# A change to a kernel

A Trainium2 kernel in Tile. Each change is traced through the code before it is run; then its result is given, and at the end why.

## The inputs

From the reference program:

~~~python
kernel_name = 'mk_macaron_d2_jaxref_r4_8c5c6d'
~~~

The reference program's inputs, by name, type and shape:

~~~text
L0_attn_x: float32 [8, 512, 256]
L0_attn_wq: float32 [256, 256]
L0_attn_wk: float32 [256, 256]
L0_attn_wv: float32 [256, 256]
L0_attn_in_proj_w: float32 [768, 256]
L0_attn_in_proj_b: float32 [768]
L0_attn_out_w: float32 [256, 256]
L0_attn_out_b: float32 [256]
L0_ffn_Wg: float32 [256, 8]
L0_ffn_W1: float32 [8, 256, 1024]
L0_ffn_b1: float32 [8, 1024]
L0_ffn_W2: float32 [8, 1024, 256]
L0_ffn_b2: float32 [8, 256]
L1_attn_w_q: float32 [16, 256, 64]
L1_attn_w_k: float32 [16, 256, 64]
L1_attn_w_v: float32 [16, 256, 64]
L1_attn_w_o: float32 [1024, 256]
L1_ffn_gate_w: float32 [16, 256]
L1_ffn_w1: float32 [16, 256, 128]
L1_ffn_w2: float32 [16, 128, 256]
L1_ffn_w3: float32 [16, 256, 128]
L1_ffn_ws1: float32 [256, 256]
L1_ffn_ws2: float32 [256, 256]
L1_ffn_ws3: float32 [256, 256]
~~~

## The kernel

This version passes the check below. Parts that the changes do not touch are left out, as marked.

~~~python
from contextlib import ExitStack
import numpy as np
import concourse.bass as bass
import concourse.tile as tile
from concourse import mybir
from concourse.masks import make_identity
F32 = mybir.dt.float32
BF16 = mybir.dt.bfloat16
I32 = mybir.dt.int32
AF = mybir.ActivationFunctionType
ALU = mybir.AluOpType
AX = mybir.AxisListType
PSUM = bass.MemoryType.PSUM
DRAM = bass.MemoryType.DRAM
P = 128
B, S, D = 8, 512, 256
NT = B * S
TT = NT // P
DC = D // P
QT = S // P
# ... lines 21 to 23 left out
ST = K0 // P
FC = FF // P
H0, HD0 = 16, 16
NEG = -1.0e30
# ... lines 28 to 30 left out
CH = 512
def bc(ap, axis, n):
    shape = list(ap.shape)
    shape.insert(axis, n)
    return ap.unsqueeze(axis).to_broadcast(shape)
class Kernel:
    def __init__(self, ctx, tc, w):
        self.tc, self.nc, self.w = tc, tc.nc, w
        nc = self.nc
        self.const = const = ctx.enter_context(tc.tile_pool(name="const", bufs=1))
# ... lines 41 to 46 left out
        self.ident = const.tile([P, P], F32, name="ident")
# ... lines 48 to 66 left out
        nc.gpsimd.iota(iota_i, pattern=[[1, P]], base=0, channel_multiplier=0)
        self.iota = const.tile([P, P], F32, name="iota")
        nc.vector.tensor_copy(self.iota, iota_i)
        tok_i = const.tile([P, TT], I32, name="tok_i")
        nc.gpsimd.iota(tok_i, pattern=[[P, TT]], base=0, channel_multiplier=1)
# ... lines 72 to 80 left out
        mv = pool.tile([P, TT, 2], F32, name="mv")
        rstd = pool.tile([P, TT], F32, name="rstd")
        G = 8
# ... lines 84 to 103 left out
        mv, rstd = stats
# ... lines 105 to 111 left out
            tp = psum.tile([P, CH], F32, name="tp", tag=tag, bufs=bufs)
# ... lines 113 to 115 left out
    def evict(self, out, in_, n):
        if n % 2:
            self.nc.scalar.copy(out, in_)
        else:
            self.nc.vector.tensor_copy(out, in_)
# ... lines 121 to 123 left out
    def _ffn0(self, ctx, n):
# ... lines 125 to 127 left out
        psum = ctx.enter_context(tc.tile_pool(name=f"f0p_{n}", bufs=2, space=PSUM))
# ... lines 129 to 142 left out
        with tc.tile_pool(name=f"f0ln_{n}", bufs=3) as lnp:
# ... lines 144 to 146 left out
                xn = lnp.tile([P, QT, D], F32, name="xn")
                xnT = lnp.tile([P, DC, CH], F32, name="xnT")
# ... lines 149 to 160 left out
        rt = ctx.enter_context(tc.tile_pool(name=f"f0r_{n}", bufs=1))
        shape = [P, E0, TT]
# ... lines 163 to 182 left out
            pp = psum.tile([P, 2, E0 * TT], F32, name="pp", tag="rt", bufs=1)
# ... lines 184 to 216 left out
        rows = rt.tile([P, E0, TT, 2 * ST], F32, name="rows")
# ... lines 218 to 223 left out
        for e in range(E0):
            nc.vector.tensor_tensor(
                rows[:, e, :, 0:ST], hot[:, e * TT : e * TT + TT, :], bc(self.tokid, 2, ST), ALU.mult
            )
        nc.vector.tensor_tensor(two, hot, bc(s.rearrange("p e t -> p (e t)"), 2, ST), ALU.mult)
        idx = pool.tile([P, E0, ST], I32, name="idx")
        gate = pool.tile([P, E0, ST], F32, name="gate")
        act = ctx.enter_context(tc.tile_pool(name=f"f0a_{n}", bufs=2))
        def indices(e):
            ps = psum.tile([P, 2 * ST], F32, name="psI", tag="psI", bufs=1)
            for tb in range(TT // 8):
                hot_lo = act.tile([P, 8, P], F32, name="hot_lo")
                nc.vector.tensor_tensor(
                    hot_lo, bc(lo[:, e, tb * 8 : tb * 8 + 8], 2, P), bc(self.iota, 1, 8), ALU.is_equal
                )
                for i in range(8):
                    t = tb * 8 + i
                    nc.tensor.matmul(
                        ps, lhsT=hot_lo[:, i, :], rhs=rows[:, e, t, :],
# ... lines 243 to 245 left out
            nc.vector.tensor_scalar(gate[:, e, :], ps[:, ST : 2 * ST], 0.5, None, ALU.mult)
        def gather(e):
            exT = act.tile([P, DC, K0], F32, name="exT")
            for h in range(ST // QT):
                ex = act.tile([P, QT, D], F32, name="ex", bufs=3)
                for i in range(QT):
                    st = h * QT + i
                    nc.gpsimd.indirect_dma_start(
                        out=ex[:, i, :], out_offset=None, in_=xn_d[:, :],
                        in_offset=bass.IndirectOffsetOnAxis(ap=idx[:, e, st : st + 1], axis=0),
                        bounds_check=NT - 1, oob_is_err=True,
                    )
                for c in range(DC):
                    tp = psum.tile([P, CH], F32, name="tp", tag="tp")
                    for i in range(QT):
                        nc.tensor.transpose(tp[:, i * P : i * P + P], ex[:, i, c * P : c * P + P], self.ident)
                    nc.vector.tensor_copy(exT[:, c, h * CH : h * CH + CH], tp)
            return exT
# ... lines 264 to 269 left out
        def expert(e, exT, w1, w2):
            for h in range(K0 // CH):
                hid = act.tile([P, FC, CH], F32, name="hid")
                for f in range(FC):
                    hp = psum.tile([P, CH], F32, name="hp", tag="h")
                    for c in range(DC):
                        nc.tensor.matmul(
                            hp, lhsT=w1[:, c, f * P : f * P + P], rhs=exT[:, c, h * CH : h * CH + CH],
                            start=(c == 0), stop=(c == DC - 1),
                        )
                    nc.scalar.activation(hid[:, f, :], hp, AF.Gelu, bias=b1[:, e, f : f + 1])
                for i in range(QT):
                    st = h * QT + i
                    op = psum.tile([P, D], F32, name="op", tag="o")
# ... lines 284 to 289 left out
                    ob = act.tile([P, D], F32, name="ob", bufs=4)
                    nc.vector.tensor_scalar(ob, op, gate[:, e, st : st + 1], None, ALU.mult)
                    nc.gpsimd.indirect_dma_start(
                        out=acc_d[:, :],
                        out_offset=bass.IndirectOffsetOnAxis(ap=idx[:, e, st : st + 1], axis=0),
                        in_=ob, in_offset=None,
                        bounds_check=NT - 1, oob_is_err=True, compute_op=ALU.add,
                    )
        wts = weights(0)
        indices(0)
        exT = gather(0)
        for e in range(E0):
            if e + 1 < E0:
                w_next = weights(e + 1)
                indices(e + 1)
                ex_next = gather(e + 1)
            expert(e, exT, *wts)
            if e + 1 < E0:
                wts, exT = w_next, ex_next
# ... lines 309 to 345 stand in the diff
    def _attn0(self, ctx):
        nc, tc, w = self.nc, self.tc, self.w
        pool = ctx.enter_context(tc.tile_pool(name="a0", bufs=1))
        work = ctx.enter_context(tc.tile_pool(name="a0w", bufs=2))
# ... lines 350 to 355 stand in the diff
            return t
        first = [load(x, D) for x in ("wqT", "wkT", "wvT")]
        cos = pool.tile([P, S], F32, name="cos_sb")
# ... lines 359 to 380 stand in the diff
            out=mask[:, S - P :], in_=mask[:, S - P :], compare_op=ALU.is_ge, fill=NEG,
            base=0, pattern=[[-1, P]], channel_multiplier=1,
        )
        maskT = pool.tile([P, P], F32, name="maskT")
        nc.gpsimd.memset(maskT, 0.0)
        nc.gpsimd.affine_select(
            out=maskT, in_=maskT, compare_op=ALU.is_ge, fill=NEG,
# ... lines 388 to 556 stand in the diff
                    t = b * QT + i
                    yp = psum.tile([P, D], F32, name="yp", tag="m", bufs=1)
                    for c in range(DC):
                        nc.tensor.matmul(
                            yp, lhsT=seq[b]["oT", i][:, c, :], rhs=wo[:, c, :], start=(c == 0), stop=(c == DC - 1)
                        )
# ... lines 563 to 603 stand in the diff
    def _attn1(self, ctx):
        nc, tc, w = self.nc, self.tc, self.w
        pool = ctx.enter_context(tc.tile_pool(name="a1", bufs=1))
        work = ctx.enter_context(tc.tile_pool(name="a1w", bufs=2))
        psum = ctx.enter_context(tc.tile_pool(name="a1p", bufs=1, space=PSUM))
        HK = H1 * DK1
        NC = HK // P
        N = B * NC
        def load(name):
            t = pool.tile([P, DC, HK], F32, name=f"{name}_sb")
            nc.sync.dma_start(out=t, in_=w[name].rearrange("(c p) o -> p c o", p=P))
            return t
        wv, wq, wk = load("w_v"), load("w_q"), load("w_k")
        wo = pool.tile([P, NC, D], F32, name="w_o_sb")
        nc.sync.dma_start(out=wo, in_=w["w_o"].rearrange("(c p) d -> p c d", p=P))
        stats = self.ln_stats(pool)
        seq, chunk = {}, {}
        def prepare(b):
            st = seq[b] = {"z": []}
            def norm(c):
                def run():
                    mv, rstd = stats
                    if c == 0:
                        st["xn"] = work.tile([P, QT, D], F32, name="xn")
                        st["xnT"] = work.tile([P, DC, CH], F32, name="xnT")
                        for i in range(QT):
                            t = b * QT + i
                            nc.vector.tensor_scalar(
                                st["xn"][:, i, :], self.x[:, t, :], mv[:, t, 0:1], rstd[:, t : t + 1],
                                ALU.subtract, ALU.mult,
                            )
                        rows = self.x[:, b * QT : b * QT + QT, :]
                        nc.gpsimd.tensor_tensor(rows, rows, st["xn"], ALU.add)
                    tp = psum.tile([P, CH], F32, name="tpn", tag="m", bufs=3)
                    for i in range(QT):
                        nc.tensor.transpose(
                            tp[:, i * P : i * P + P], st["xn"][:, i, c * P : c * P + P], self.ident
                        )
                    self.evict(st["xnT"][:, c, :], tp, c)
                return run
            def value(i, h):
                def run():
                    if i == 0 and h == 0:
                        st["v"] = work.tile([P, QT, HK], F32, name="v")
                    pp = psum.tile([P, CH], F32, name="pv", tag="m", bufs=3)
                    for k in range(DC):
                        nc.tensor.matmul(
                            pp, lhsT=st["xnT"][:, k, i * P : i * P + P], rhs=wv[:, k, h * CH : h * CH + CH],
                            start=(k == 0), stop=(k == DC - 1),
                        )
                    nc.vector.tensor_copy(st["v"][:, i, h * CH : h * CH + CH], pp)
                return run
            return [norm(c) for c in range(DC)] + [
                value(i, h) for i in range(QT) for h in range(HK // CH)
            ]
        def heads(n):
            b, c = divmod(n, NC)
            ch = chunk[n] = {}
            def side(a):
                def run():
                    pp = psum.tile([P, CH], F32, name="pq", tag="m", bufs=3)
                    for k in range(DC):
                        nc.tensor.matmul(
                            pp, lhsT=(wq, wk)[a][:, k, c * P : c * P + P], rhs=seq[b]["xnT"][:, k, :],
                            start=(k == 0), stop=(k == DC - 1),
                        )
                    t = ch[a] = work.tile([P, CH], F32, name=f"qk{a}", bufs=3)
                    if a == 0:
                        nc.scalar.mul(t, pp, 1.0 / DK1**0.5)
                    else:
                        nc.vector.tensor_copy(t, pp)
                return run
            return [side(0), side(1)]
        def scores(g):
            n, half = divmod(g, 2)
            ch, q, k = chunk[n], chunk[n][0], chunk[n][1]
            if half == 0:
                ch["sums"] = work.tile([P, QT, 2], F32, name="sums", bufs=3)
            sps = []
            for i in range(2):
                qt = 2 * half + i
                sp = psum.tile([P, 2, CH], F32, name="sp", tag="s", bufs=2)
                sps.append(sp)
                for j in range(2):
                    r = slice(DK1 * j, DK1 * j + DK1)
                    nc.tensor.matmul(
                        sp[:, j, :], lhsT=q[r, qt * P : qt * P + P], rhs=k[r, :], start=True, stop=True
                    )
            for i, sp in enumerate(sps):
                qt = 2 * half + i
                nmax = work.tile([P, 2], F32, name="nmax", bufs=4)
                nc.vector.tensor_reduce(nmax, sp, AX.X, ALU.max, negate=True)
                ex = ch["ex", qt] = work.tile([P, 2, CH], F32, name="ex", bufs=4)
                for j in range(2):
                    nc.scalar.activation(
                        ex[:, j, :], sp[:, j, :], AF.Exp,
                        bias=nmax[:, j : j + 1], accum_out=ch["sums"][:, qt, j : j + 1],
                    )
        def turn(n, qt):
            ch = chunk[n]
            if qt == 0:
                ch["eT"] = work.tile([P, 2, QT, CH], F32, name="eT")
            for j in range(2):
                tp = psum.tile([P, QT, P], F32, name="tp", tag="m", bufs=3)
                for k in range(QT):
                    nc.tensor.transpose(tp[:, k, :], ch["ex", qt][:, j, k * P : k * P + P], self.ident)
                self.evict(ch["eT"][:, j, :, qt * P : qt * P + P], tp, j)
        def products(n):
            b, c = divmod(n, NC)
            ch = chunk[n]
            def run():
                zp = psum.tile([P, CH], F32, name="zp", tag="z", bufs=1)
                for k in range(QT):
                    for j in range(2):
                        at = (2 * c + j) * DK1
                        nc.tensor.matmul(
                            zp[DK1 * j : DK1 * j + DK1, :], lhsT=seq[b]["v"][:, k, at : at + DK1],
                            rhs=ch["eT"][:, j, k, :], start=(k == 0), stop=(k == QT - 1),
                        )
                rec = work.tile([P, QT, 2], F32, name="rec", bufs=3)
                nc.vector.reciprocal(rec, ch["sums"])
                wide = work.tile([P, QT, 2, DK1], F32, name="wide")
                nc.gpsimd.tensor_copy(wide, bc(rec, 3, DK1))
                ch["wide"], ch["zp"] = wide, zp
            def scale():
                rp = psum.tile([P, CH], F32, name="rp", tag="m", bufs=3)
                for qt in range(QT):
                    nc.tensor.transpose(
                        rp[:, qt * P : qt * P + P], ch["wide"][:, qt].rearrange("p h d -> p (h d)"), self.ident
                    )
                rs = work.tile([P, CH], F32, name="rs")
                nc.scalar.copy(rs, rp)
                zn = work.tile([P, CH], F32, name="zn", bufs=10)
                nc.vector.tensor_tensor(zn, ch["zp"], rs, ALU.mult)
                seq[b]["z"].append(zn)
            return [run, scale]
        def project(b):
            def out(i):
                def run():
                    t = b * QT + i
                    yp = psum.tile([P, D], F32, name="yp", tag="m", bufs=3)
                    for c in range(NC):
                        nc.tensor.matmul(
                            yp, lhsT=seq[b]["z"][c][:, i * P : i * P + P], rhs=wo[:, c, :],
                            start=(c == 0), stop=(c == NC - 1),
                        )
                    nc.vector.tensor_tensor(self.x[:, t, :], self.x[:, t, :], yp, ALU.add)
                return run
            return [out(i) for i in range(QT)]
        with tc.manual_schedule(engines={mybir.EngineType.PE}):
# ... lines 754 to 791 left out
        shape = [P, TT, n]
        left = pool.tile(shape, F32, name=f"left{n}")
# ... lines 794 to 813 left out
    def _ffn1(self, ctx, n, out):
        nc, tc, w = self.nc, self.tc, self.w
        pool = ctx.enter_context(tc.tile_pool(name=f"f1_{n}", bufs=1))
        work = ctx.enter_context(tc.tile_pool(name=f"f1w_{n}", bufs=2))
        psum = ctx.enter_context(tc.tile_pool(name=f"f1p_{n}", bufs=1, space=PSUM))
# ... lines 819 to 835 left out
        stats = self.ln_stats(pool)
        xnT = [pool.tile([P, DC, CH], F32, name=f"xnT{g}") for g in range(NT // CH)]
        lg = psum.tile([P, TT, E1], F32, name="lg", tag="lg")
        for g in range(NT // CH):
            xn = work.tile([P, QT, D], F32, name="xn")
# ... lines 841 to 849 left out
        nc.vector.tensor_reduce(m, lg, AX.X, ALU.max)
        nc.vector.tensor_tensor(coef, lg, bc(m, 2, E1), ALU.subtract)
        nc.scalar.activation(coef, coef, AF.Exp)
        m = pool.tile([P, TT], F32, name="m", bufs=2)
        nc.vector.tensor_reduce(m, coef, AX.X, ALU.add)
        nc.vector.reciprocal(m, m)
        nc.vector.tensor_tensor(coef, coef, bc(m, 2, E1), ALU.mult)
# ... lines 857 to 859 left out
        nc.vector.tensor_reduce(best.rearrange("p t g -> p (t g)"), grouped, AX.X, ALU.max)
        gmask = self.topk(pool, best, N_GROUPS, TOPK_GROUPS)
        masked = pool.tile([P, TT, E1], F32, name="masked")
        nc.vector.tensor_tensor(
            masked.rearrange("p t (g j) -> p (t g) j", g=N_GROUPS), grouped,
            bc(gmask.rearrange("p t g -> p (t g)"), 2, GS), ALU.mult,
        )
        sel = self.topk(pool, masked, E1, TOPK)
        nc.vector.scalar_tensor_tensor(coef, coef, 0.5, sel, ALU.mult, ALU.mult)
        def hidden(g, wa, wb):
            hs = []
            for wt in (wa, wb):
                hp = psum.tile([P, CH], F32, name="hp", tag="h", bufs=4)
                for c in range(DC):
                    nc.tensor.matmul(hp, lhsT=wt[:, c, :], rhs=xnT[g][:, c, :], start=(c == 0), stop=(c == DC - 1))
                hs.append(hp)
            sg = work.tile([P, CH], F32, name="sg")
            nc.scalar.activation(sg, hs[0], AF.Silu)
            a = work.tile([P, CH], F32, name="a", bufs=4)
            nc.vector.tensor_tensor(a, sg, hs[1], ALU.mult)
            return a
        def outputs(g, a, rhs, e):
            for i in range(QT):
                t = g * QT + i
                yp = psum.tile([P, D], F32, name="yp", tag="y", bufs=3)
                for c, (at, wt) in enumerate(zip(a, rhs)):
                    nc.tensor.matmul(
                        yp, lhsT=at[:, i * P : i * P + P], rhs=wt, start=(c == 0), stop=(c == len(a) - 1)
                    )
                nc.vector.scalar_tensor_tensor(
                    self.x[:, t, :], yp, 0.5 if e is None else coef[:, t, e : e + 1], self.x[:, t, :],
                    ALU.mult, ALU.add,
                )
        out_rows = None if out is None else out.rearrange("(t p) d -> p t d", p=P)
        pending = None
        for g in range(NT // CH):
            jobs = [None, *range(E1)]
            for e in jobs:
                if e is None:
                    cols = [slice(c * P, c * P + P) for c in range(SC)]
# ... lines 900 to 904 left out
                if pending is not None:
                    outputs(*pending)
                    if out is not None and pending[0] != g:
                        self.store(out_rows, pending[0])
                pending = nxt
        outputs(*pending)
        if out is not None:
            self.store(out_rows, pending[0])
    def store(self, rows, g):
        ts = slice(g * QT, g * QT + QT)
        self.nc.sync.dma_start(out=rows[:, ts, :], in_=self.x[:, ts, :])
def tile_kernel(tc, w, out):
    with ExitStack() as ctx:
        k = Kernel(ctx, tc, w)
        k.ffn0(0)
        k.attn0()
        k.ffn0(1)
        k.ffn1(0)
        k.attn1()
        k.ffn1(1, out)
def rope_tables():
    i = np.arange(D // 2, dtype=np.float32)
    theta = np.power(np.float32(10000.0), np.float32(-2.0) * (i - np.float32(1.0)) / np.float32(D))
    ang = np.arange(S, dtype=np.float32)[:, None] * theta.astype(np.float32)[None, :]
    return np.ascontiguousarray(np.cos(ang).T), np.ascontiguousarray(np.sin(ang).T)
# ... lines 930 to 943 stand in the diff
        "W1": i["L0_ffn_W1"],
        "b1": i["L0_ffn_b1"].reshape(E0 * FC, P).T,
        "W2": i["L0_ffn_W2"],
        "b2": i["L0_ffn_b2"],
        "wqT": i["L0_attn_wq"][perm].T,
        "wkT": i["L0_attn_wk"][perm].T,
# ... lines 950 to 960 stand in the diff
        "w_k": i["L1_attn_w_k"].transpose(1, 0, 2).reshape(D, H1 * DK1),
        "w_v": i["L1_attn_w_v"].transpose(1, 0, 2).reshape(D, H1 * DK1),
        "w_o": i["L1_attn_w_o"],
        "gate_wT": i["L1_ffn_gate_w"].T,
        "w1": i["L1_ffn_w1"],
        "w3": i["L1_ffn_w3"],
        "w2": i["L1_ffn_w2"],
        "ws1": i["L1_ffn_ws1"],
        "ws3": i["L1_ffn_ws3"],
        "ws2": i["L1_ffn_ws2"],
    }
def program(arrays, body):
    import concourse.bacc as bacc
    nc = bacc.Bacc("TRN2", target_bir_lowering=False, num_devices=1)
    w = {
        name: nc.dram_tensor(f"in_{name}", a.shape, mybir.dt.from_np(a.dtype), kind="ExternalInput").ap()
        for name, a in arrays.items()
    }
# ... lines 979 to 982 left out
def kernel(**inputs):
    from concourse.bass_utils import run_bass_kernel_spmd
    arrays = {k: np.ascontiguousarray(v) for k, v in layouts({k: np.asarray(v) for k, v in inputs.items()}).items()}
    nc = program(arrays, tile_kernel)
    r = run_bass_kernel_spmd(nc, [{f"in_{k}": v for k, v in arrays.items()}], core_ids=[0])
    return r.results[0]["out_0"].reshape(B, S, D)
~~~

## The check

Each version is built for the chip and then run in the instruction-level simulator with its race detector on. The run must end, and the outputs must be finite and agree with the reference within bounds. A version can fail by a data race, a semaphore race, a deadlock, NaN or inf, wrong values, a read of memory that it has not written, or a refusal by the build. The simulator fills memory that was never written with NaN and refuses most reads of bytes that still belong to an earlier tile. Tile gives a tile its slot at its first write; tiles of one tag take their slots in the order in which the code first writes them, while other ready work may be reordered; a deadlock over slots is found when the kernel is built. The race detector takes semaphore waits and drains, with what follows from them, as order. Queue order serves between TensorE's matmuls and transposes, except in the row-tile case below; on another engine it does not order a compute instruction's write after an earlier compute instruction's read, whatever the distance. It also counts as data races, when nothing orders them, two engines on one PSUM bank and 32-partition quadrant, reads included; two matmuls from different row tiles of one tiling mode into one bank and quadrant; and two Pool instructions in which different Q7 cores both read or both write the same 16 partitions, the cores being counted from each operand's start partition. A wait on an engine's compute instruction covers its earlier compute instructions. Most reads of SBUF or PSUM bytes last written under another tensor's name are refused, padding included.

## Change 1, to the kernel above

~~~diff
--- before.py
+++ after.py
@@ -309,37 +309,6 @@
         for g in range(4):
             ts = slice(g * 8, g * 8 + 8)
             nc.sync.dma_start(out=self.x[:, ts, :], in_=acc_rows[:, ts, :])
-    def attend(self, units, epool, psum):
-        nc = self.nc
-        def products(n, nk, ex, values, done):
-            for j in range(2):
-                tp = psum.tile([P, CH], F32, name="tp", tag="m", bufs=3)
-                for k in range(nk):
-                    nc.tensor.transpose(tp[:, k * P : k * P + P], ex[:, j, k * P : k * P + P], self.ident)
-                exT = epool.tile([P, CH], F32, name="eT", bufs=4)
-                self.evict(exT[:, : nk * P], tp[:, : nk * P], n + j)
-                for k in range(nk):
-                    out, v = values(j, k)
-                    nc.tensor.matmul(
-                        out, lhsT=exT[:, k * P : k * P + P], rhs=v, start=(k == 0), stop=(k == nk - 1)
-                    )
-            done()
-        pending = None
-        for n, (scores, nk, sums, values, done) in enumerate(units):
-            sp = psum.tile([P, 2, CH], F32, name="sp", tag="s", bufs=2)
-            scores(sp)
-            nmax = epool.tile([P, 2], F32, name="nmax", bufs=4)
-            nc.vector.tensor_reduce(nmax, sp[:, :, : nk * P], AX.X, ALU.max, negate=True)
-            ex = epool.tile([P, 2, CH], F32, name="ex", bufs=3)
-            for j in range(2):
-                nc.scalar.activation(
-                    ex[:, j, : nk * P], sp[:, j, : nk * P], AF.Exp,
-                    bias=nmax[:, j : j + 1], accum_out=sums[:, j : j + 1],
-                )
-            if pending is not None:
-                products(*pending)
-            pending = (n, nk, ex, values, done)
-        products(*pending)
     def attn0(self):
         with ExitStack() as ctx:
             self._attn0(ctx)
@@ -350,6 +319,8 @@
         psum = ctx.enter_context(tc.tile_pool(name="a0p", bufs=1, space=PSUM))
         NC = H0 // 4
         N = B * NC
+        G = N * QT
+        LEAD = 6
         def load(name, cols):
             t = pool.tile([P, DC, cols], F32, name=f"{name}_sb")
             nc.sync.dma_start(out=t, in_=w[name].rearrange("(c p) o -> p c o", p=P))
@@ -359,22 +330,16 @@
         nc.sync.dma_start(out=cos, in_=w["cosT"])
         sin = pool.tile([P, S], F32, name="sin_sb")
         nc.sync.dma_start(out=sin, in_=w["sinT"])
-        second = [load(x, NC * P) for x in ("wqiT", "wkiT")]
-        bqk = pool.tile([P, 2, NC], F32, name="bqk_sb")
+        second = [load(x, D) for x in ("wqiT", "wkiT")]
+        bqk = pool.tile([P, 2, DC], F32, name="bqk_sb")
         nc.sync.dma_start(out=bqk, in_=w["bqk"].rearrange("p (a c) -> p a c", a=2))
         wvi = load("wviT", D)
         wo = load("owT", D)
-        bv = pool.tile([P, D], F32, name="bv_sb")
-        nc.sync.dma_start(out=bv, in_=w["bv"].to_broadcast([P, D]))
+        bv = pool.tile([P, DC], F32, name="bv_sb")
+        nc.sync.dma_start(out=bv, in_=w["bv"])
         bo = pool.tile([P, D], F32, name="bo_sb")
         nc.sync.dma_start(out=bo, in_=w["bo"].to_broadcast([P, D]))
         nc.vector.tensor_scalar(bqk[:, 0, :], bqk[:, 0, :], 1.0 / HD0**0.5, None, ALU.mult)
-        lane = pool.tile([P, 1], I32, name="lane")
-        nc.gpsimd.iota(lane, pattern=[[0, 1]], base=0, channel_multiplier=1)
-        nc.vector.tensor_scalar(lane, lane, 31, None, ALU.bitwise_and)
-        unit_row = pool.tile([P, 1], F32, name="unit_row")
-        nc.vector.tensor_scalar(unit_row, lane, float(HD0), None, ALU.is_equal)
-        nc.vector.tensor_scalar(bqk[:, 1, :], bqk[:, 1, :], unit_row, None, ALU.add)
         mask = pool.tile([P, S], F32, name="mask")
         nc.gpsimd.memset(mask, 0.0)
         nc.gpsimd.affine_select(
@@ -388,169 +353,126 @@
             base=0, pattern=[[1, P]], channel_multiplier=-1,
         )
         tops = []
-        for i in range(2):
+        for i in range(3):
             t = pool.tile([P, QT, 4, 32], F32, name=f"top{i}")
             nc.gpsimd.memset(t, 0.0)
             tops.append(t)
+        wide = []
+        for i in range(6):
+            q = pool.tile([P, CH], F32, name=f"wideq{i}")
+            nc.gpsimd.memset(q, 0.0)
+            k = pool.tile([P, CH], F32, name=f"widek{i}")
+            nc.gpsimd.memset(k, 1.0)
+            wide.append((q, k))
+        bvw = pool.tile([P, DC, P], F32, name="bvw")
+        nc.vector.tensor_copy(bvw, bc(bv, 2, P))
+        bp = psum.tile([P, D], F32, name="bp", tag="m", bufs=1)
+        for c in range(DC):
+            nc.tensor.matmul(bp, lhsT=bvw[:, c, :], rhs=wo[:, c, :], start=(c == 0), stop=(c == DC - 1))
+        nc.vector.tensor_tensor(bo, bo, bp, ALU.add)
         stats = self.ln_stats(pool)
         seq, chunk = {}, {}
-        def prepare(b):
-            st = seq[b] = {}
-            def norm(c):
+        def normal(b):
+            def run():
+                mv, rstd = stats
+                st = seq[b] = {}
+                xn = st["xn"] = work.tile([P, QT, D], F32, name="xn", bufs=1)
+                st["xnT"] = work.tile([P, DC, CH], F32, name="xnT")
+                for i in range(QT):
+                    t = b * QT + i
+                    nc.vector.tensor_scalar(
+                        xn[:, i, :], self.x[:, t, :], mv[:, t, 0:1], rstd[:, t : t + 1],
+                        ALU.subtract, ALU.mult,
+                    )
+                rows = self.x[:, b * QT : b * QT + QT, :]
+                nc.gpsimd.tensor_tensor(rows, rows, bc(bo, 1, QT), ALU.add)
+            return run
+        def turned(b, c):
+            def run():
+                st = seq[b]
+                tp = psum.tile([P, CH], F32, name="tp", tag="m", bufs=1)
+                for i in range(QT):
+                    nc.tensor.transpose(
+                        tp[:, i * P : i * P + P], st["xn"][:, i, c * P : c * P + P], self.ident
+                    )
+                nc.scalar.copy(st["xnT"][:, c, :], tp)
+            return run
+        def rope(b, n):
+            def half(c, k):
                 def run():
-                    mv, rstd = stats
-                    if c == 0:
-                        st["xn"] = work.tile([P, QT, D], F32, name="xn")
-                        st["xnT"] = work.tile([P, DC, CH], F32, name="xnT")
-                        for i in range(QT):
-                            t = b * QT + i
-                            nc.vector.tensor_scalar(
-                                st["xn"][:, i, :], self.x[:, t, :], mv[:, t, 0:1], rstd[:, t : t + 1],
-                                ALU.subtract, ALU.mult,
-                            )
-                        rows = self.x[:, b * QT : b * QT + QT, :]
-                        nc.gpsimd.tensor_tensor(rows, rows, bc(bo, 1, QT), ALU.add)
-                    tp = psum.tile([P, CH], F32, name="tp", tag="m", bufs=1)
-                    for i in range(QT):
-                        nc.tensor.transpose(
-                            tp[:, i * P : i * P + P], st["xn"][:, i, c * P : c * P + P], self.ident
-                        )
-                    nc.scalar.copy(st["xnT"][:, c, :], tp)
-                return run
-            def rope(n, c):
-                def run():
-                    pp = psum.tile([P, CH], F32, name="pp", tag="m", bufs=1)
-                    for k in range(DC):
-                        nc.tensor.matmul(
-                            pp, lhsT=first[n][:, k, c * P : c * P + P], rhs=st["xnT"][:, k, :],
-                            start=(k == 0), stop=(k == DC - 1),
-                        )
-                    xc = work.tile([P, CH], F32, name=f"xc{c}")
-                    nc.vector.tensor_tensor(xc, pp, cos, ALU.mult)
-                    xs = work.tile([P, CH], F32, name=f"xs{c}")
-                    nc.vector.tensor_tensor(xs, pp, sin, ALU.mult)
+                    st = seq[b]
+                    if k == 0:
+                        st["pp"] = psum.tile([P, CH], F32, name="pp", tag="m", bufs=1)
+                    nc.tensor.matmul(
+                        st["pp"], lhsT=first[n][:, k, c * P : c * P + P], rhs=st["xnT"][:, k, :],
+                        start=(k == 0), stop=(k == DC - 1),
+                    )
+                    if k < DC - 1:
+                        return
+                    raw = work.tile([P, CH], F32, name="raw")
+                    nc.scalar.copy(raw, st["pp"])
+                    xc = work.tile([P, CH], F32, name=f"xc{c}", bufs=1)
+                    nc.gpsimd.tensor_tensor(xc, raw, cos, ALU.mult)
+                    xs = work.tile([P, CH], F32, name=f"xs{c}", bufs=1)
+                    nc.gpsimd.tensor_tensor(xs, raw, sin, ALU.mult)
                     st["half", c] = (xc, xs)
                     if c == 1:
-                        r = st["rope", n] = work.tile([P, DC, CH], F32, name=f"rope{n}")
+                        r = st["rope", n] = work.tile([P, DC, CH], F32, name=f"rope{n}", bufs=2 if n == 0 else 1)
                         (ec, es), (oc, os_) = st["half", 0], st["half", 1]
                         nc.gpsimd.tensor_tensor(r[:, 0, :], ec, os_, ALU.add)
                         nc.gpsimd.tensor_tensor(r[:, 1, :], oc, es, ALU.subtract)
                 return run
-            def value(i):
+            return [half(c, k) for c in range(DC) for k in range(DC)]
+        def value(b, i):
+            def run():
+                st = seq[b]
+                if i == 0:
+                    st["v"] = work.tile([P, QT, H0, 32], F32, name="v")
+                    nc.gpsimd.memset(st["v"][:, :, :, HD0:], 1.0)
+                pp = psum.tile([P, D], F32, name="pv", tag="m", bufs=1)
+                for k in range(DC):
+                    nc.tensor.matmul(
+                        pp, lhsT=st["rope", 2][:, k, i * P : i * P + P], rhs=wvi[:, k, :],
+                        start=(k == 0), stop=(k == DC - 1),
+                    )
+                nc.scalar.copy(st["v"][:, i, :, :HD0], pp.rearrange("p (h d) -> p h d", h=H0))
+            return run
+        def sides(b, m):
+            def half(a, k):
                 def run():
-                    if i == 0:
-                        st["v"] = work.tile([P, QT, H0, 32], F32, name="v")
-                        nc.gpsimd.memset(st["v"][:, :, :, HD0:], 1.0)
-                    pp = psum.tile([P, D], F32, name="pv", tag="m", bufs=1)
-                    for k in range(DC):
-                        nc.tensor.matmul(
-                            pp, lhsT=st["rope", 2][:, k, i * P : i * P + P], rhs=wvi[:, k, :],
-                            start=(k == 0), stop=(k == DC - 1),
-                        )
-                    nc.vector.tensor_tensor(
-                        st["v"][:, i, :, :HD0], pp.rearrange("p (h d) -> p h d", h=H0),
-                        bv.rearrange("p (h d) -> p h d", h=H0), ALU.add,
-                    )
+                    st = seq[b]
+                    if k == 0:
+                        st["pq"] = psum.tile([P, CH], F32, name="pq", tag="m", bufs=1)
+                    nc.tensor.matmul(
+                        st["pq"], lhsT=second[a][:, k, m * P : m * P + P], rhs=st["rope", a][:, k, :],
+                        start=(k == 0), stop=(k == DC - 1),
+                    )
+                    if k < DC - 1:
+                        return
+                    t = work.tile([P, CH], F32, name=f"qk{a}")
+                    nc.scalar.activation(
+                        t, st["pq"], AF.Identity, bias=bqk[:, a, m : m + 1], scale=(1.0 / HD0**0.5, 1.0)[a]
+                    )
+                    for u in range(2):
+                        n = NC * b + 2 * m + u
+                        ch = chunk.setdefault(n, {})
+                        to = ch[a] = wide[n % 6][a]
+                        for h in range(4):
+                            nc.sync.dma_start(
+                                out=to[32 * h : 32 * h + HD0, :],
+                                in_=t[(4 * u + h) * HD0 : (4 * u + h + 1) * HD0, :],
+                            )
                 return run
-            return (
-                [norm(c) for c in range(DC)]
-                + [rope(n, c) for n in (2, 0, 1) for c in range(DC)]
-                + [value(i) for i in range(QT)]
-            )
-        def heads(n):
-            b, c = divmod(n, NC)
-            ch = chunk[n] = {}
-            def side(a):
-                def run():
-                    pp = psum.tile([P, CH], F32, name="pq", tag="m", bufs=1)
-                    for k in range(DC):
-                        nc.tensor.matmul(
-                            pp, lhsT=second[a][:, k, c * P : c * P + P], rhs=seq[b]["rope", a][:, k, :],
-                            start=(k == 0), stop=(k == DC - 1),
-                        )
-                    t = ch[a] = work.tile([P, CH], F32, name=f"qk{a}", bufs=3)
-                    nc.scalar.activation(
-                        t, pp, AF.Identity, bias=bqk[:, a, c : c + 1], scale=(1.0 / HD0**0.5, 1.0)[a]
-                    )
-                return run
-            return [side(0), side(1)]
-        def top(n, qt):
-            ch, q, k = chunk[n], chunk[n][0], chunk[n][1]
-            wd = (qt + 1) * P
-            for u in range(2):
-                sp = psum.tile([P, 2, CH], F32, name="sp", tag="s", bufs=3)
-                for j in range(2):
-                    r = slice(32 * (2 * u + j), 32 * (2 * u + j) + HD0)
-                    nc.tensor.matmul(
-                        sp[:, j, :wd], lhsT=q[r, qt * P : qt * P + P], rhs=k[r, :wd], start=True, stop=True
-                    )
-                for j in range(2):
-                    junk = work.tile([P, CH], F32, name="junk")
-                    nc.vector.tensor_tensor_reduce(
-                        out=junk[:, :wd], in0=sp[:, j, :wd], in1=mask[:, S - wd :], scale=1.0, scalar=NEG,
-                        op0=ALU.add, op1=ALU.max,
-                        accum_out=tops[n % 2][:, qt, 2 * u + j, HD0 : HD0 + 1],
-                    )
-        def lower(n):
-            tp = psum.tile([P, CH], F32, name="tpm", tag="m", bufs=1)
-            for qt in range(QT):
-                nc.tensor.transpose(
-                    tp[:, qt * P : qt * P + P], tops[n % 2][:, qt].rearrange("p h d -> p (h d)"), self.ident
-                )
-            nc.vector.tensor_tensor(chunk[n][0], chunk[n][0], tp, ALU.subtract)
-        def exps(n, kt, u):
-            ch, q, k = chunk[n], chunk[n][0], chunk[n][1]
-            wd = (QT - kt) * P
-            sp = psum.tile([P, 2, CH], F32, name="st", tag="s", bufs=3)
-            for j in range(2):
-                r = slice(32 * (2 * u + j), 32 * (2 * u + j) + HD0 + 1)
-                nc.tensor.matmul(
-                    sp[:, j, :wd], lhsT=k[r, kt * P : kt * P + P], rhs=q[r, kt * P :], start=True, stop=True
-                )
-            nc.vector.tensor_tensor(sp[:, :, :P], sp[:, :, :P], bc(maskT, 1, 2), ALU.add)
-            ex = ch["ex", kt, u] = work.tile([P, 2, CH], F32, name="ex", bufs=6)
-            nc.scalar.activation(ex[:, :, :wd], sp[:, :, :wd], AF.Exp)
-        def products(n, kt):
-            b, c = divmod(n, NC)
-            ch = chunk[n]
-            wd = (QT - kt) * P
-            if kt == 0:
-                ch["z"] = psum.tile([P, CH], F32, name="z", tag="z", bufs=1)
-            for h in range(4):
-                nc.tensor.matmul(
-                    ch["z"][32 * h : 32 * h + 32, kt * P :], lhsT=seq[b]["v"][:, kt, 4 * c + h, :],
-                    rhs=ch["ex", kt, h // 2][:, h % 2, :wd], start=(kt == 0), stop=(kt == QT - 1),
-                )
-        def divide(n):
-            b, c = divmod(n, NC)
-            if c == 0:
-                seq[b]["o"] = work.tile([P, QT, D], F32, name="o")
-            zs = work.tile([P, CH], F32, name="zs")
-            nc.scalar.copy(zs, chunk[n]["z"])
-            def run():
-                tp = psum.tile([P, QT, 4, 32], F32, name="tpz", tag="m", bufs=1)
-                for qt in range(QT):
-                    nc.tensor.transpose(
-                        tp[:, qt].rearrange("p h d -> p (h d)"), zs[:, qt * P : qt * P + P], self.ident
-                    )
-                rec = work.tile([P, QT, 4], F32, name="rec", bufs=3)
-                nc.vector.reciprocal(rec, tp[:, :, :, HD0])
-                nc.vector.tensor_tensor(
-                    seq[b]["o"][:, :, 4 * c * HD0 : 4 * (c + 1) * HD0].rearrange("p q (h d) -> p q h d", h=4),
-                    tp[:, :, :, :HD0], bc(rec, 3, HD0), ALU.mult,
-                )
-            return [run]
+            return [half(a, k) for a in range(2) for k in range(DC)]
         def project(b):
             def side(i):
                 def run():
-                    t = b * QT + i
                     o = seq[b]["o"]
                     tp = psum.tile([P, DC, P], F32, name="tpo", tag="m", bufs=1)
                     for c in range(DC):
                         nc.tensor.transpose(tp[:, c, :], o[:, i, c * P : c * P + P], self.ident)
-                    oT = work.tile([P, DC, P], F32, name="oT")
+                    oT = seq[b]["oT", i] = work.tile([P, DC, P], F32, name="oT")
                     nc.scalar.copy(oT, tp)
-                    seq[b]["oT", i] = oT
                 return run
             def out(i):
                 def run():
@@ -563,41 +485,153 @@
                     nc.vector.tensor_tensor(self.x[:, t, :], self.x[:, t, :], yp, ALU.add)
                 return run
             return [f(i) for i in range(QT) for f in (side, out)]
-        with tc.manual_schedule(engines={mybir.EngineType.PE}):
-            for piece in prepare(0) + heads(0) + heads(1):
-                piece()
-            for qt in (3, 2, 1, 0):
-                top(0, qt)
-            fill, later, coming = [], [], prepare(1)
-            for n in range(N):
+        def top(t):
+            n, i = divmod(t, QT)
+            qt = (2, 3, 0, 1)[i]
+            ch, q, k = chunk[n], chunk[n][0], chunk[n][1]
+            wd = (qt + 1) * P
+            sps = [psum.tile([P, 2, CH], F32, name="sp", tag="s", bufs=3) for _ in range(2)]
+            for h in range(4):
+                r = slice(32 * h, 32 * h + HD0)
+                nc.tensor.matmul(
+                    sps[h // 2][:, h % 2, :wd], lhsT=q[r, qt * P : qt * P + P], rhs=k[r, :wd],
+                    start=True, stop=True,
+                )
+            def reduce(h):
+                junk = work.tile([P, CH], F32, name="junk", bufs=1)
+                nc.vector.tensor_tensor_reduce(
+                    out=junk[:, :wd], in0=sps[h // 2][:, h % 2, :wd], in1=mask[:, S - wd :],
+                    scale=1.0, scalar=NEG, op0=ALU.add, op1=ALU.max,
+                    accum_out=tops[n % 3][:, qt, h, HD0 : HD0 + 1],
+                )
+            return reduce
+        def lower(n):
+            def run():
+                tp = psum.tile([P, CH], F32, name="tpm", tag="m", bufs=1)
+                for qt in range(QT):
+                    nc.tensor.transpose(
+                        tp[:, qt * P : qt * P + P], tops[n % 3][:, qt].rearrange("p h d -> p (h d)"), self.ident
+                    )
+                q = chunk[n][2] = work.tile([P, CH], F32, name="qm")
+                nc.vector.tensor_tensor(q, chunk[n][0], tp, ALU.subtract)
+            return run
+        def exps(n, kt):
+            ch, q, k = chunk[n], chunk[n][2], chunk[n][1]
+            wd = (QT - kt) * P
+            sts = [psum.tile([P, 2, CH], F32, name="st", tag="s", bufs=3) for _ in range(2)]
+            for h in range(4):
+                r = slice(32 * h, 32 * h + HD0 + 1)
+                nc.tensor.matmul(
+                    sts[h // 2][:, h % 2, :wd], lhsT=k[r, kt * P : kt * P + P], rhs=q[r, kt * P :],
+                    start=True, stop=True,
+                )
+            def finish(u):
+                st = sts[u]
+                nc.vector.tensor_tensor(st[:, :, :P], st[:, :, :P], bc(maskT, 1, 2), ALU.add)
+                ex = ch["ex", kt, u] = work.tile([P, 2, CH], F32, name="ex", bufs=6)
+                nc.scalar.activation(ex[:, :, :wd], st[:, :, :wd], AF.Exp)
+            return finish
+        def products(n, kt):
+            b, c = divmod(n, NC)
+            ch = chunk[n]
+            wd = (QT - kt) * P
+            if kt == 0:
+                ch["z"] = psum.tile([P, CH], F32, name="z", tag="z", bufs=1)
+            for h in range(4):
+                nc.tensor.matmul(
+                    ch["z"][32 * h : 32 * h + 32, kt * P :], lhsT=seq[b]["v"][:, kt, 4 * c + h, :],
+                    rhs=ch["ex", kt, h // 2][:, h % 2, :wd], start=(kt == 0), stop=(kt == QT - 1),
+                )
+            if kt == QT - 1:
+                zs = ch["zs"] = work.tile([P, CH], F32, name="zs")
+                nc.scalar.copy(zs, ch["z"])
+        def divide(n):
+            def run():
                 b, c = divmod(n, NC)
-                if c == 2 and b + 2 < B:
-                    coming = prepare(b + 2)
-                lower(n)
-                fill += later
-                later = []
-                take = len(coming) if c == 1 else 3
-                fill, coming = fill + coming[:take], coming[take:]
-                if n + 2 < N:
-                    fill += heads(n + 2)
-                for kt in range(QT):
-                    if n + 1 < N:
-                        top(n + 1, QT - 1 - kt)
-                    exps(n, kt, 0)
-                    if kt > 0:
-                        products(n, kt - 1)
-                    elif fill:
-                        fill.pop(0)()
-                    exps(n, kt, 1)
-                    left = QT - kt
-                    for _ in range(-(-len(fill) // left)):
-                        fill.pop(0)()
-                products(n, QT - 1)
-                later = divide(n)
-                if c == NC - 1:
-                    later += project(b)
-            for piece in later:
-                piece()
+                if c == 0:
+                    seq[b]["o"] = work.tile([P, QT, D], F32, name="o")
+                tp = psum.tile([P, CH], F32, name="tpz", tag="m", bufs=1)
+                for qt in range(QT):
+                    nc.tensor.transpose(
+                        tp[:, qt * P : qt * P + P], chunk[n]["zs"][:, qt * P : qt * P + P], self.ident
+                    )
+                tz = work.tile([P, QT, 4, 32], F32, name="tz")
+                nc.scalar.copy(tz.rearrange("p q h d -> p (q h d)"), tp)
+                rec = work.tile([P, QT, 4], F32, name="rec", bufs=3)
+                nc.vector.reciprocal(rec, tz[:, :, :, HD0])
+                nc.gpsimd.tensor_tensor(
+                    seq[b]["o"][:, :, 4 * c * HD0 : 4 * (c + 1) * HD0].rearrange("p q (h d) -> p q h d", h=4),
+                    tz[:, :, :, :HD0], bc(rec, 3, HD0), ALU.mult,
+                )
+            return run
+        def first_half(b):
+            u = []
+            if b + 1 < B:
+                u += rope(b + 1, 1) + sides(b + 1, 0)
+            if b > 0:
+                u += project(b - 1)
+            return u
+        def second_half(b):
+            u = []
+            if b + 2 < B:
+                u += [normal(b + 2)]
+            if b + 1 < B:
+                u += sides(b + 1, 1) + rope(b + 1, 2)
+            if b + 2 < B:
+                u += [turned(b + 2, c) for c in range(DC)] + rope(b + 2, 0)
+            if b + 1 < B:
+                u += [value(b + 1, i) for i in range(QT)]
+            return u
+        E = mybir.EngineType
+        with tc.manual_schedule(engines={E.PE, E.DVE, E.Activation}):
+            start = [normal(0)] + [turned(0, c) for c in range(DC)] + rope(0, 0) + rope(0, 1)
+            start += sides(0, 0) + [normal(1)] + rope(0, 2) + sides(0, 1)
+            start += [turned(1, c) for c in range(DC)] + [value(0, i) for i in range(QT)] + rope(1, 0)
+            head = 4 + 2 + 4 + 4 + 4 + 1
+            for unit in start[:head]:
+                unit()
+            rest = start[head:]
+            for t in range(LEAD):
+                reduce = top(t)
+                reduce(0)
+                reduce(1)
+                for _ in range(-(-len(rest) // (LEAD - t))):
+                    rest.pop(0)()
+                reduce(2)
+                reduce(3)
+            lower(0)()
+            units, at = [], 0
+            for g in range(G):
+                n, kt = divmod(g, QT)
+                b, half = divmod(g, 8)[0] // 2, (g // 8) % 2
+                if g % 8 == 0:
+                    units = (first_half, second_half)[half](b)
+                    at = 0
+                upto = -(-len(units) * (g % 8 + 1) // 8)
+                now = units[at:upto]
+                at = upto
+                if kt == 1 and n > 0:
+                    now.insert(0, divide(n - 1))
+                if kt == 3 and n + 1 < N:
+                    now.insert(0, lower(n + 1))
+                early = len(now) // 2
+                reduce = top(g + LEAD) if g + LEAD < G else (lambda h: None)
+                reduce(0)
+                reduce(1)
+                for unit in now[:early]:
+                    unit()
+                finish = exps(n, kt)
+                reduce(2)
+                finish(0)
+                reduce(3)
+                finish(1)
+                if g > 0:
+                    products(*divmod(g - 1, QT))
+                for unit in now[early:]:
+                    unit()
+            products(N - 1, QT - 1)
+            for unit in [divide(N - 1)] + project(B - 1):
+                unit()
     def attn1(self):
         with ExitStack() as ctx:
             self._attn1(ctx)
@@ -930,14 +964,9 @@
 def layouts(i):
     perm = np.concatenate([np.arange(0, D, 2), np.arange(1, D, 2)])
     in_w, in_b = i["L0_attn_in_proj_w"], i["L0_attn_in_proj_b"]
-    def padded(rows):
-        r = rows.reshape(H0, HD0, -1)
-        out = np.zeros((H0, 32, r.shape[2]), rows.dtype)
-        out[:, :HD0] = r
-        return out.reshape(H0 * 32, -1)
     cos, sin = rope_tables()
     bq, bk, bv = in_b[:D], in_b[D : 2 * D], in_b[2 * D :]
-    bqk = [padded(b[:, None]).reshape(H0 // 4, P).T for b in (bq, bk)]
+    bqk = [b.reshape(DC, P).T for b in (bq, bk)]
     return {
         "x": i["L0_attn_x"].reshape(NT, D),
         "Wg": i["L0_ffn_Wg"],
@@ -950,11 +979,11 @@
         "wvT": i["L0_attn_wv"][perm].T,
         "cosT": cos,
         "sinT": sin,
-        "wqiT": padded(in_w[:D])[:, perm].T,
-        "wkiT": padded(in_w[D : 2 * D])[:, perm].T,
+        "wqiT": in_w[:D][:, perm].T,
+        "wkiT": in_w[D : 2 * D][:, perm].T,
         "bqk": np.concatenate(bqk, axis=1),
         "wviT": in_w[2 * D :][:, perm].T,
-        "bv": bv[None, :],
+        "bv": bv.reshape(DC, P).T,
         "owT": i["L0_attn_out_w"].T,
         "bo": i["L0_attn_out_b"][None, :],
         "w_q": i["L1_attn_w_q"].transpose(1, 0, 2).reshape(D, H1 * DK1),
~~~

### Trace

1. The hunks, in order.
 - `attend` is removed.
 - `_attn0` gains `G = N * QT` and `LEAD = 6`.
 - `second` shrinks to D columns, `bqk` to [P, 2, DC] and `bv` to [P, DC]. The `lane`/`unit_row` code goes.
 - `tops` grows from 2 to 3. `wide` (6 q/k pairs), `bvw` and `bp` (tag "m") are new, and `bo` absorbs bv.
 - `prepare` and `heads` become `normal`, `turned`, `rope`, `value` and `sides`. `rope` and `sides` are split into units of one matmul each; their tiles `pp` and `pq` use tag "m", bufs=1.
 - `top`, `lower`, `exps`, `products` and `divide` are rewritten over tags "s" (3), "z" (1) and "m" (1).
 - The driver loop is new, under `manual_schedule(engines={E.PE, E.DVE, E.Activation})`.
 - `layouts` drops the padding and transposes `bv`.

2. `attend`: is it still called? The printed `_attn0` and `_attn1` have their own `products` and never name `attend`. No wait that the remaining code uses is lost, because Tile derives the waits from tile accesses.

3. PSUM count. Tag "s" holds [P, 2, 512] F32 = 4 KiB = 2 banks, times 3 = 6. Tag "z" is 1 and tag "m" is 1. That totals 8 of 8 banks, so the build has room, and "m" has exactly one slot for every kind of tile that names it.

4. Bias folding. `bv.reshape(DC, P).T` gives bv[p, c] = bv[c*128+p]. `bvw` repeats it over 128 columns, so `bp` on each row is bv times `owT`, shape [128, 256], 1 KiB in one bank. Softmax rows sum to 1, so adding this to `bo` gives the same result as adding bv to the values. `nc.vector.tensor_tensor(bo, bo, bp, ALU.add)` has one PSUM input, which is legal for VectorE. This runs before the manual block, and `bp` is released after the add.

5. The `wide` rows. Each head takes 32 partitions: the DMA writes rows 32h to 32h+15, and the memsets fill the rest (q with 0, k with 1). `top` reads only rows 32h to 32h+15. `exps` reads 17 rows, where k's row 16 is 1 and `qm`'s row 16 is 0 minus the transposed maximum, since `tops` column HD0 maps to partition 32h+16. Every byte read has a writer under the same name. The 1/sqrt(16) scale meets a bias already scaled at `bqk[:, 0, :]`.

6. The split units. In `rope`, `half(c, 0)` creates `st["pp"]` and issues the `start=True` matmul. `half(c, 1)` issues the `stop` matmul, and only then comes `nc.scalar.copy(raw, st["pp"])`. `sides` does the same with `pq`. Between the two halves the single "m" slot is held. Question: can another "m" tile be first written between them?

7. Prologue. `start` has 1+2+4+4+4+1+4+4+2+4+4 = 34 units and `head` is 19, which ends inside `rope(0, 2)`: the 16 units through `normal(1)`, then half(0,0), half(0,1) and half(1,0). The `pp` of c=1 is therefore open when `top(0)` runs. `top` writes only "s" tiles, and the next popped unit is half(1,1), which closes it. The 15 remaining units go as 3, 3, 3, 2, 2, 2. Other splits meet only `top` calls as well. All 15 are popped before `lower(0)()`, so the prologue never opens a second "m" tile inside a pair.

8. Main loop, first trips. N = 8*4 = 32. At g=0, b=0 and half=0, so `units = first_half(0)` = `rope(1, 1) + sides(1, 0)`. That is 4 + 4 = 8 units, because `project` needs b > 0. `upto = -(-8 * (g % 8 + 1) // 8)` = g+1, which is one unit per trip.
 - g=0: `now` = [rope half(0,0)]. Neither insertion applies. `pp` for c=0 opens.
 - g=1: kt is 1 but n is 0, so no `divide` is inserted. half(0,1) closes `pp`, and the copy follows.
 - g=2: `now` = [half(1,0)]. `pp` for c=1 takes the "m" slot, with its k=0 matmul on PE.
 - g=3: kt is 3 and n+1 = 1 < 32, so `now.insert(0, lower(1))` gives [`lower(1)`, half(1,1)].

9. Order at g=3. `early` = 2//2 = 1, so `lower(1)` runs before `exps`, and half(1,1) runs after `products`. `lower` executes `tp = psum.tile([P, CH], F32, name="tpm", tag="m", bufs=1)` and transposes into it. That first write needs the slot of `pp`. `pp` is released only after all its accessors, among them the k=1 matmul and `nc.scalar.copy(raw, st["pp"])`.

10. Could the k=1 matmul go ahead of the transposes? It is ready work once its operands exist, and free scheduling could move it. Here PE is in the `manual_schedule` set, so the TensorE stream follows the written order: `tpm` transposes, `exps` matmuls, `products`, then half(1,1). The transposes wait for the release of `pp`, and the release waits for a matmul behind them on the same queue. This is a closed cycle. The body of `manual_schedule` is not printed; the reading rests on its name and on the PE engine being listed. The Trainium skill's TensorE page states that matmuls start and finish in program order, with only weight loads pulled ahead, so the hardware queue offers no escape either.

11. Could a second slot exist? Every attn0 use of tag "m" says bufs=1, and step 3 shows no ninth bank. The slot cannot double.

12. Is this a one-off? At g=5 (n=1, kt=1), `divide(0)` goes in front of `sides` half(0,1), while `pq` opened at g=4 is still held. At g=7, `lower(2)` goes in front of `sides` half(1,1). The 16-unit halves move in twos and stay aligned, but the first trips are already blocked.

13. Remaining places. `tops[n % 3]`: with a lead of 6 groups, `top` reaches n+1 or n+2, so three buffers keep `lower(n+1)` clear of newer writes. `wide[n % 6]` is rewritten by tracked DMAs. `project(b-1)` starts at the fifth trip of its half, after `divide(4b-1)` at the second trip. In SBUF the visible new space is mainly `wide`, 12 × 2 KiB, partly offset by smaller buffer counts; the full sum cannot be formed because the const lines are left out.

14. Weighing. The value algebra, the banks and the initialised rows close. The single "m" slot does not: at g=3 the transposes of `lower(1)` stand in front of the matmul that would let `pp` be released. The cycle is certain on the first pass of the loop if PE keeps the written order. Slot deadlocks are found when the kernel is built, so the expected failure is a deadlock ahead of any numeric result.

Verdict before the run: it deadlocks (chance of passing: 5 in 100).

### Result

The version deadlocked.

~~~text
DeadlockException: Deadlock detected!
Tile v_4983 (needed by I-4984, InstMemset from kernel.py::431) is waiting for a slot of tag 'v' (without tag= or offset=, a tile's tag is its name) of pool 'a0w' (bufs=2); all of that tag's slots are held by v_3520, v_4234.
Tile tpm_3720 (needed by I-3721, InstMatmult from kernel.py::512) is waiting for a slot of tag 'm' of pool 'a0p' (bufs=1); all of that tag's slots are held by pp_3708.
If the tiles on a line above must be live at the same time, raise bufs= for their tag or give some of them another tag.
  line 1015, in kernel: nc = program(arrays, tile_kernel)
  line 1009, in program: with tile.TileContext(nc) as tc:
~~~

## Trying a fix

Steps 9 and 10 found it: pp_3708 is the half-open rope tile, tpm_3720 the tile of `lower(1)`; v_4983 is stalled behind them. A trip must end with its pair closed. Step 13 misses that `first_half(7)` starts `project(6)` before `divide(27)`; it moves to the empty `second_half(7)`.

~~~diff
--- before.py
+++ after.py
@@ -422,4 +422,5 @@
                         nc.gpsimd.tensor_tensor(r[:, 0, :], ec, os_, ALU.add)
                         nc.gpsimd.tensor_tensor(r[:, 1, :], oc, es, ALU.subtract)
+                run.closes = k == DC - 1
                 return run
             return [half(c, k) for c in range(DC) for k in range(DC)]
@@ -463,4 +464,5 @@
                                 in_=t[(4 * u + h) * HD0 : (4 * u + h + 1) * HD0, :],
                             )
+                run.closes = k == DC - 1
                 return run
             return [half(a, k) for a in range(2) for k in range(DC)]
@@ -569,9 +571,9 @@
             if b + 1 < B:
                 u += rope(b + 1, 1) + sides(b + 1, 0)
-            if b > 0:
+            if 0 < b < B - 1:
                 u += project(b - 1)
             return u
         def second_half(b):
-            u = []
+            u = project(b - 1) if b == B - 1 else []
             if b + 2 < B:
                 u += [normal(b + 2)]
@@ -609,4 +611,6 @@
                     at = 0
                 upto = -(-len(units) * (g % 8 + 1) // 8)
+                if upto < len(units) and getattr(units[upto], "closes", False):
+                    upto += 1
                 now = units[at:upto]
                 at = upto
~~~

Each trip now ends with "m" closed, also in the 19-unit and 12-unit second halves, so `lower` and `divide` may stand first. `project(6)` starts at g=120, after `divide(27)` at g=113. In written order the live "s" tiles peak at 3, and `z`, `v`, `o` and `qm` fit their counts. The risks left are the SBUF total, likely near 200 KiB per partition, and a race the deadlock hid. Passing is the likelier outcome. Chance of passing: 77 in 100.

The patched version passed the check.

The run confirms the patch as a whole: it cures the fault, because the open pair closes before `lower` or `divide` takes the slot. It was not run on a chip. "A trip must end with its pair closed" is too strong: placing the inserted unit after the closing half would also do. No pair of the main loop straddles two trips any more. Moving `project(6)` was not tested alone. The forecast's 200 KiB rests partly on left-out const lines.

## Why change 1 failed

The deciding rule comes from the code and the message: a one-slot tag cannot serve a second tile while the holder's last use stands later in an order that `manual_schedule` keeps. Before the change each `"m"` tile of `rope` and `heads` was filled and read within one unit, so no insertion could fall inside.

A second fault, which no run showed, has its own rule: a read placed ahead of its writer in the written order gets no wait for it. `project(6)` must therefore follow `divide(27)`, which writes the last head columns of `o`.

On a chip. The build stops while the instructions are being ordered, so no program exists and nothing reaches a chip.

The trace in hindsight. Steps 8 to 10 decided it: the trips, the open `pp` and the fixed PE order recount correctly, and step 10's reading of the unprinted `manual_schedule` agrees with the result.

One sentence of step 13 is false: "`project(b-1)` starts at the fifth trip of its half". For b=7, `first_half(7)` holds only the 8 units of `project(6)`, so `side(0)` runs at the first trip, before `divide(27)` at the second. It would read head columns of `o` not yet written; the deadlock came first, so this was not seen in a run. The patched version moves these units to `second_half(7)`.

Step 12, "The 16-unit halves move in twos and stay aligned", omits `second_half`, which has 19 units for b=0: `lower` at its fourth trip and `divide` at its sixth again precede a closing half.

To carry over. When an accumulation on a one-slot PSUM tag is split into separately queued units under a fixed engine order, run the queue through every insertion point and check that no other tile of that tag is written between the opening and the closing unit. Run the last batch too, where shorter unit lists shift later work ahead of its producer.
